# Macaron block: causal linear attention between two half-weighted feed-forward layers

A Trainium2 kernel in raw Bass, and a series of changes to it. Each change is traced through the code, then its result is given.

The kernel walks the tokens in blocks of `BLK` = 512, four tiles of 128, and its main loop over `j` overlaps the first feed-forward half of block `j + 2`, the attention of block `j` and the second half of block `j - 1`. The residual rows sit in a ring of `SLOTS` = 5 buffers that are loaded and stored by DMA. The tensor engine runs the transposes and matmuls, with many operands split into a high and a low part; the scalar, vector and Pool engines share activations, masks, statistics and adds. Attention keeps a running state `S` and a running key sum `z4`, and divides `qT` by the denominator through `den`, `rec`, `spread` and `qnorm`. Every order between engines comes from `then_inc` and `e.wait_ge`, where `Waits` leaves out a wait whose value was already passed, and `spot` maps each product passed to `give` to one of seven of the eight PSUM banks.

## The inputs

The reference program's inputs, by name, type and shape:

~~~text
L0_attn_x: float32 [16, 1024, 512]
L0_attn_w_attn: float32 [512, 1536]
L0_attn_w_proj: float32 [512, 512]
L0_ffn_Win: float32 [512, 64]
L0_ffn_bin_: float32 [64]
L0_ffn_W1: float32 [64, 16]
L0_ffn_b1: float32 [64, 16]
L0_ffn_W2: float32 [64, 16]
L0_ffn_b2: float32 [64]
L0_ffn_Wout: float32 [64, 512]
L0_ffn_bout: float32 [512]
~~~

## The kernel

This version passes the check below. Parts that the changes do not touch are left out, as marked.

~~~python
from contextlib import ExitStack
import concourse.bass as bass
from concourse import mybir
F32 = mybir.dt.float32
F32R = mybir.dt.float32r
ALU = mybir.AluOpType
ACT = mybir.ActivationFunctionType
P = 128
TILES = 4
BLK = P * TILES
SLOTS = 5
D = 32
KC = 4
M = 64
INNER = 16
HB = BLK // 2
LN_EPS, EPS = 1e-5, 1e-6
L1, L3, L2 = 0, 1, 2
QPOS = {0: 1, 1: 2, 3: 3, 2: 4}
class Waits:
    def __init__(self, eng):
        self.eng, self.passed = eng, {}
    def wait_ge(self, sem, value):
        if value > self.passed.get(id(sem), 0):
            self.passed[id(sem)] = value
            self.eng.wait_ge(sem, value)
def f32(ap):
    return ap.bitcast(F32)
def macaron_kernel(nc, x, w_attn, w_proj, Win, bin_, W1, b1, W2, b2, Wout, bout, out):
    B, T, C = x.shape
    NB = B * T // BLK
    PER = T // BLK
# ... lines 33 to 36 left out
    with ctx:
        def sb(name, shape, dt=F32):
            return ctx.enter_context(nc.sbuf_tensor(name, shape, dt))
        def sem(name):
            return ctx.enter_context(nc.semaphore(name))
# ... lines 42 to 46 left out
        ident, tri = sb("ident", [P, P]), sb("tri", [P, P])
        heads_of, chans_of = sb("heads_of", [P, 4, D]), sb("chans_of", [P, 4, P])
        w1c, b1c, w2c = sb("w1c", [P, INNER]), sb("b1c", [P, INNER]), sb("w2c", [P, INNER])
        binc, b2c = sb("binc", [P, 1]), sb("b2c", [P, 1])
# ... lines 51 to 53 left out
        xh, xl = sb("xh", [P, KC, BLK], F32R), sb("xl", [P, KC, BLK], F32R)
        qT, kT = sb("qT", [P, 4, BLK]), sb("kT", [P, 4, BLK])
        v = sb("v", [P, TILES, C])
        A = sb("A", [P, 4, 4, P])
        ktok = [sb(f"ktok{i}", [P, C]) for i in range(2)]
        S = sb("S", [P, 4, P])
# ... lines 60 to 65 left out
        z4 = sb("z4", [P, 4, BLK])
        rden = sb("rden", [P, P])
        zc = sb("zc", [P, 4])
        st = sb("st", [P, 3, TILES, 6])
# ... lines 70 to 72 left out
        bank = [ctx.enter_context(nc.psum_tensor(f"bank{i}", [P, 512], F32)) for i in range(8)]
        NUM = 4
# ... lines 75 to 77 left out
        s_wa = [sem(f"s_wa{n}") for n in range(3)]
        s_const, s_whi, s_wlo, s_walo = (sem(f"s_{n}") for n in ("const", "whi", "wlo", "walo"))
        s_mbout, s_hbout = sem("s_mbout"), sem("s_hbout")
        s_bn, s_ag, s_ve, s_pw, s_nmr, s_xn = ([sem(f"s_{n}{i}") for i in range(3)]
# ... lines 82 to 87 left out
        s_p, s_relu, s_exp, s_elu = ([sem(f"s_{n}{i}") for i in range(2)] for n in ("p", "relu", "exp", "elu"))
        s_scan, s_zc, s_zq, s_den, s_rd, s_rec, s_rb, s_qn = (
            sem(f"s_{n}") for n in ("scan", "zc", "zq", "den", "rd", "rec", "rb", "qn"))
        s_pv, s_v, s_kt, s_ktok = (sem(f"s_{n}") for n in ("pv", "v", "kt", "ktok"))
# ... lines 92 to 95 left out
        def mid(j):
            return 0 <= j < NB
        def last(j):
            return 0 <= j - 1 < NB
        def pre(j):
            return 0 <= j and j + 2 < NB
        def nxt(j):
            return 0 <= j and j + 1 < NB
        def nth_read(b, t):
            return 7 * (b // PER) + TILES * (b % PER) + t
        def nth_update(b, t):
            return 7 * (b // PER) + TILES * (b % PER) + t + 1
        def updates(b, t):
            return not (b % PER == PER - 1 and t == TILES - 1)
        def reads_none(b, t):
            return b % PER == 0 and t == 0
        def hid(j, i):
            return 16 * (j + 1) + i + 1
        def gat(j, s):
            return 2 * (j + 1) + s + 1
        EARLY, LATE = (0, 1, 2, 3, 5, 6, 7), (5, 6, 7)
        def emptied(kind, b, i):
            if kind == "bout":
                return s_hbout, 1
            if kind in ("q", "k"):
                return s_elu[kind == "k"], 4 * b + (QPOS[i] if kind == "q" else i + 1)
            if kind in ("c0", "c1"):
                return s_ylf[kind == "c1"], 4 * b + i + 1
# ... lines 124 to 127 left out
            if kind == "den":
                return s_rd, b + 1
            return {"rb": s_qn, "v": s_v, "key": s_ktok, "xT": s_xTl, "y": s_x2}[kind], 4 * b + i + 1
        spot, came = {}, {}
        def give(ring, products):
            for n, (kind, b, i) in enumerate(products):
                k = ring[n % len(ring)]
                spot[kind, b, i] = k, came.get(k)
                came[k] = emptied(kind, b, i)
# ... lines 137 to 139 left out
        for j in range(NB + 2):
            def there(*products):
                return [(kind, b, i) for kind, b, i in products
                        if 0 <= b < NB and not (kind in ("c1", "o1") and b < 2) and not (kind == "xT" and b == 0)
                        and not (kind == "up" and not updates(b, i))]
# ... lines 145 to 156 left out
            if mid(j):
                for h in range(4):
                    came[h] = s_am[h] if h % 2 else s_ac[h // 2], 4 * j + TILES
        win_st = ffr[0][:, 0, :].rearrange("p (k m) -> p k m", k=KC)
        wo_st = z4[:, 0, :]
        wa_st = [qT, kT, v]
        wp_st = A[:, :, :, :].rearrange("p h g n -> p h (g n)")
        WALO = {1: 1, 0: 2, 2: 3}
        ALL_SMALL = 16 * 10
# ... lines 166 to 169 left out
            def load(b):
                s = b % SLOTS
                if b >= SLOTS:
                    e.wait_ge(s_st[s], 16 * (b // SLOTS))
                eng.dma_start(res[s][:, :, :], xv[b]).then_inc(s_ld[s], 16)
# ... lines 175 to 189 left out
            eng.dma_start(wp_st, w_proj.rearrange("(k p) n -> p k n", p=P)).then_inc(s_wp, 16)
            load(2)
            load(3)
            load(4)
            for b in range(NB):
                e.wait_ge(s_fadd[0], 4 * b + TILES)
                s = b % SLOTS
                eng.dma_start(ov[b], res[s][:, :, :]).then_inc(s_st[s], 16)
                if b + SLOTS < NB:
                    load(b + SLOTS)
            for b in range(NB - SLOTS, NB):
                e.wait_ge(s_st[b % SLOTS], 16 * (b // SLOTS + 1))
        @block.gpsimd
        def _(eng):
            e = Waits(eng)
            eng.memset(ident[:, :], 0.0).then_inc(s_const, 1)
            eng.memset(tri[:, :], 1.0).then_inc(s_const, 1)
            eng.memset(heads_of[:, :, :], 0.0).then_inc(s_const, 1)
            eng.memset(S[:, :, :], 0.0).then_inc(s_const, 1)
            eng.memset(mhalf[:, :], -0.5).then_inc(s_const, 1)
            e.wait_ge(s_const, 1)
            eng.affine_select(out=ident[:, :], in_=ident[:, :], compare_op=ALU.not_equal, fill=1.0,
                              base=0, pattern=[[-1, P]], channel_multiplier=1).then_inc(s_const, 1)
            e.wait_ge(s_const, 2)
            eng.affine_select(out=tri[:, :], in_=tri[:, :], compare_op=ALU.is_ge, fill=0.0,
                              base=0, pattern=[[1, P]], channel_multiplier=-1).then_inc(s_const, 1)
            eng.memset(chans_of[:, :, :], 0.0).then_inc(s_const, 1)
            for g in range(4):
                for h in range(4):
                    e.wait_ge(s_const, 8 + 4 * g + h)
                    eng.memset(heads_of[D * h:D * h + D, g, 4 * g + h:4 * g + h + 1], 1.0).then_inc(s_const, 1)
            for t in range(TILES):
                e.wait_ge(s_const, 24 + t)
                eng.affine_select(out=chans_of[:, :, :].rearrange("p g (h d) -> p g h d", h=4),
                                  in_=chans_of[:, :, :].rearrange("p g (h d) -> p g h d", h=4),
                                  compare_op=ALU.not_equal, fill=1.0, base=-D * t,
                                  pattern=[[-4, 4], [-1, 4], [0, D]], channel_multiplier=1).then_inc(s_const, 1)
            def rstds(n, b):
                e.wait_ge(s_ag[n], 4 * b + TILES)
                e.wait_ge(s_xn[n], 4 * b)
                eng.tensor_scalar(nmr[:, n, :], mv[:, n, :, 1], LN_EPS, None, ALU.add).then_inc(s_ve[n], 1)
                e.wait_ge(s_ve[n], b + 1)
                eng.tensor_tensor(rstd[:, n, :], nmr[:, n, :], mhalf[:, :], ALU.pow).then_inc(s_pw[n], 1)
            def weights_lo(n):
                if n == "p":
                    e.wait_ge(s_whi, 6)
                    eng.tensor_tensor(wp_l[:, :, :], wp_st, f32(wp_h[:, :, :]), ALU.subtract).then_inc(s_walo, 1)
                else:
                    w = slice(n * C, n * C + C)
                    e.wait_ge(s_whi, 2 + WALO[n])
                    eng.tensor_tensor(wa_l[:, :, w], wa_st[n][:, :, :], f32(wa_h[:, :, w]), ALU.subtract).then_inc(s_walo, 1)
            def bias(half, b, t):
                n = L1 if half else L3
                e.wait_ge(s_xn[n], 4 * b + TILES)
                e.wait_ge(s_hbout, 1)
                r = res[b % SLOTS]
                eng.tensor_tensor(r[:, t, :], r[:, t, :], hbout[:, :], ALU.add).then_inc(s_bias[half], 1)
            def zsum(b, g):
                z = z4[:, g, :]
                e.wait_ge(s_scan, 4 * b + g + 1)
                e.wait_ge(s_elu[0], 4 * b + QPOS[g])
                eng.tensor_copy(zc[:, g:g + 1], z[:, BLK - 1:BLK]).then_inc(s_zc, 1)
                e.wait_ge(s_zc, 4 * b + g + 1)
                eng.tensor_tensor(z, qT[:, g, :], z, ALU.mult).then_inc(s_zq, 1)
            def mask(b, t, h):
                e.wait_ge(s_const, 8)
                e.wait_ge(s_ac[h // 2], 4 * b + t + 1)
                eng.tensor_tensor(A[:, h, :, :], A[:, h, :, :], tri[:, :].unsqueeze(1).to_broadcast([P, 4, P]),
                                  ALU.mult).then_inc(s_am[h], 1)
            rstds(L1, 0)
            rstds(L1, 1)
# ... lines 261 to 307 left out
        def _(eng):
            e = Waits(eng)
            def copy(dst, src, done):
                eng.activation(dst, src, ACT.Copy).then_inc(done, 1)
# ... lines 312 to 327 left out
            def chunk(half, b, c):
                o = c % 2
                e.wait_ge(s_ch[half], 4 * b + c + 1)
                if c >= 2:
                    e.wait_ge(s_fi[half], 4 * b + c - 1)
                elif half == 1 and b >= 2:
                    e.wait_ge(s_fi[0], 4 * (b - 3) + c + 3)
                    e.wait_ge(s_po, 4 * (b - 2))
                elif half == 1 and b == 1:
                    e.wait_ge(s_fi[1], c + 3)
                elif half == 0:
                    e.wait_ge(s_po, 4 * b + c + 3)
                copy(yh[o][:, :, :], bank[spot[f"c{half}", b, c][0]][:, :].rearrange("p (g t) -> p g t", g=4), s_yhf[half])
            def ff_shift(half, b):
                e.wait_ge(s_fi[half], 4 * b + 4)
                e.wait_ge(s_small, ALL_SMALL)
                e.wait_ge(s_fs[0], 2 * b if half == 0 else 2 * (b - 2))
                e.wait_ge(s_fs[1], 2 * b if half else 2 * min(b + 3, NB) - (0 if b + 3 > NB else 2))
                for s in range(2):
                    here, there_ = slice(M * s, M * s + M), slice(M - M * s, 2 * M - M * s)
                    w = slice(HB * s, HB * s + HB)
                    eng.activation(fft[here, :], bank[NUM][there_, w], ACT.Identity,
                                   bias=binc[there_, 0:1]).then_inc(s_ft[half], 1)
            def hidden(j, i, lo, hi):
                if i == 0:
                    if hi == 2:
                        e.wait_ge(s_fs[1], 2 * (j + 2) + 2)
                    if lo == 0:
                        e.wait_ge(s_fs[0], 2 * (j - 1) + 2)
                e.wait_ge(s_hm, hid(j, i) - 2)
                eng.activation(ffr[i % 2][:, lo:hi, :], ffs[:, lo:hi, :], ACT.Relu,
                               bias=b1c[:, i:i + 1], scale=w1c[:, i:i + 1]).then_inc(s_hr, 1)
            def gates(j, lo, hi):
                for s in range(2):
                    here = slice(M * s, M * s + M)
                    e.wait_ge(s_hm, hid(j, 15))
                    e.wait_ge(s_fo[1], 4 * min(j + 2, NB))
                    e.wait_ge(s_fo[0], 4 * (j - 1))
                    copy(gate[here, lo:hi, s, :], acc[here, lo:hi, :], s_gh)
            def channels(b, t):
                e.wait_ge(s_xT, 4 * b + t + 1)
                e.wait_ge(s_pv, 4 * b)
                src = bank[spot["xT", b, t][0]][:, :].rearrange("p (c t) -> p c t", c=KC)
                copy(xh[:, :, t * P:t * P + P], src, s_xTh)
            def project(b, which, g):
                dst = (qT, kT)[which]
                k = spot["qk"[which], b, g][0]
                n = 4 * b + (g + 1 if which else QPOS[g])
                e.wait_ge(s_p[which], n)
                e.wait_ge(s_walo, WALO[which])
                e.wait_ge(s_kt, 4 * b)
                eng.activation(dst[:, g, :], bank[k][:, :], ACT.Relu, scale=-1.0).then_inc(s_relu[which], 1)
                e.wait_ge(s_relu[which], n)
                eng.activation(dst[:, g, :], dst[:, g, :], ACT.Exp, scale=-1.0).then_inc(s_exp[which], 1)
            def values(b, t):
                e.wait_ge(s_pv, 4 * b + t + 1)
                e.wait_ge(s_walo, WALO[2])
                if b:
                    if updates(b - 1, t):
                        e.wait_ge(s_up, nth_update(b - 1, t))
                    else:
                        e.wait_ge(s_num, 4 * (b - 1) + t + 1)
                copy(v[:, t, :], bank[spot["v", b, t][0]][:, :], s_v)
            def key(b, t):
                e.wait_ge(s_kt, 4 * b + t + 1)
                if b or t >= 2:
                    pb, pt = (b, t - 2) if t >= 2 else (b - 1, t + 2)
                    e.wait_ge(s_up, nth_update(pb, pt) if updates(pb, pt) else nth_update(pb, pt - 2))
                copy(ktok[t % 2][:, :], bank[spot["key", b, t][0]][:, :], s_ktok)
            def score(b, t, h):
                e.wait_ge(s_num, 4 * b + t)
                e.wait_ge(s_walo, 4)
                e.wait_ge(s_sc[h], 4 * b + t + 1)
                copy(A[:, h, :, :], bank[h][:, :].rearrange("p (g i) -> p g i", g=4), s_ac[h // 2])
            def ysplit(b, t):
                o = t % 2
                e.wait_ge(s_num, 4 * b + t + 1)
                if t >= 2:
                    e.wait_ge(s_po, 4 * b + t - 1)
                else:
                    e.wait_ge(s_fi[0], 4 * (b - 1) + t + 3)
                    e.wait_ge(s_fi[1], min(4 * (b + 2) + t + 3, 4 * NB))
                    e.wait_ge(s_po, 4 * b)
                copy(yh[o][:, :, :], bank[NUM][:, :].rearrange("p (g i) -> p g i", g=4), s_yh)
            e.wait_ge(s_win, 16)
            copy(win[:, :, 0:M], win_st, s_whi)
            e.wait_ge(s_wo, 32)
            copy(wo_h[:, :], wo_st, s_whi)
            e.wait_ge(s_mbout, 1)
            eng.activation(hbout[:, :], bank[spot["bout", 0, 0][0]][:, :], ACT.Copy, scale=0.5).then_inc(s_hbout, 1)
            for b in range(2):
                for t in range(TILES):
# ... lines 420 to 425 left out
                for s in range(2):
                    here, there_ = slice(M * s, M * s + M), slice(M - M * s, 2 * M - M * s)
                    w = slice(HB * s, HB * s + HB)
                    eng.activation(fft[here, :], bank[NUM][there_, w], ACT.Identity,
                                   bias=binc[there_, 0:1]).then_inc(s_ft[1], 1)
            e.wait_ge(s_wa[1], 16)
# ... lines 432 to 451 left out
            for j in range(NB + 2):
                lo, hi = (0 if last(j) else 1), (2 if pre(j) else 1)
                ff = last(j) or pre(j)
                def hid_all(*which):
                    for i in which:
                        if ff:
                            hidden(j, i, lo, hi)
# ... lines 459 to 560 left out
        def _(eng):
            e = Waits(eng)
            def stats(n, b, t):
# ... lines 564 to 570 left out
                if t == TILES - 1:
                    e.wait_ge(s_pw[n], b + 1)
                    e.wait_ge(s_ag[n], 4 * b + TILES)
                    eng.scalar_tensor_tensor(nmr[:, n, :], mv[:, n, :, 0], -1.0, rstd[:, n, :],
                                             ALU.mult, ALU.mult).then_inc(s_nmr[n], 1)
            def stats_of_sum(n, b, t):
                e.wait_ge(s_x2 if n == L3 else s_fadd[1], 4 * b + t + 1)
                stats(n, b, t)
            def lo_part(dst, src, hi, done):
                eng.tensor_tensor(dst, src, f32(hi), ALU.subtract).then_inc(done, 1)
            def chunk(half, b, c):
                o = c % 2
                e.wait_ge(s_yhf[half], 4 * b + c + 1)
                if c >= 2:
                    e.wait_ge(s_fi[half], 4 * b + c - 1)
                lo_part(yl[o][:, :, :], bank[spot[f"c{half}", b, c][0]][:, :].rearrange("p (g t) -> p g t", g=4),
                        yh[o][:, :, :], s_ylf[half])
            def ff_add(half, b):
                e.wait_ge(s_ft[half], 2 * b + 2)
                for s in range(2):
                    here, w = slice(M * s, M * s + M), slice(HB * s, HB * s + HB)
                    if half and b >= 2:
                        e.wait_ge(s_hr, hid(b - 3, 15))
                    if not half:
                        e.wait_ge(s_hr, hid(b, 15))
                    eng.tensor_tensor(ffs[here, 1 if half == 1 and b != 0 else 0, :], bank[NUM][here, w], fft[here, :],
                                      ALU.add).then_inc(s_fs[half], 1)
            def hidden(j, i, lo, hi):
                r = ffr[i % 2]
                e.wait_ge(s_hr, hid(j, i))
                if i == 0:
                    e.wait_ge(s_small, ALL_SMALL)
                    e.wait_ge(s_gl, gat(j - 1, 1))
                    eng.tensor_scalar(acc[:, lo:hi, :], r[:, lo:hi, :], w2c[:, 0:1], b2c[:, 0:1],
                                      ALU.mult, ALU.add).then_inc(s_hm, 1)
                else:
                    e.wait_ge(s_hm, hid(j, i) - 1)
                    eng.scalar_tensor_tensor(acc[:, lo:hi, :], r[:, lo:hi, :], w2c[:, i:i + 1], acc[:, lo:hi, :],
                                             ALU.mult, ALU.add).then_inc(s_hm, 1)
            def gates(j, lo, hi):
                for s in range(2):
                    here, there_ = slice(M * s, M * s + M), slice(M - M * s, 2 * M - M * s)
                    e.wait_ge(s_gh, gat(j, s))
                    e.wait_ge(s_hm, hid(j, 15))
                    lo_part(gate[there_, lo:hi, s, :], acc[here, lo:hi, :], gate[here, lo:hi, s, :], s_gl)
            def ff_out(half, b, t):
                r = res[b % SLOTS]
                e.wait_ge(s_fo[half], 4 * b + t + 1)
                e.wait_ge(s_bias[half], 4 * b + t + 1)
                eng.scalar_tensor_tensor(r[:, t, :], bank[spot[f"o{half}", b, t][0]][:, :], 0.5, r[:, t, :],
                                         ALU.mult, ALU.add).then_inc(s_fadd[half], 1)
            def channels(b, t):
                e.wait_ge(s_xTh, 4 * b + t + 1)
                w = slice(t * P, t * P + P)
                lo_part(xl[:, :, w], bank[spot["xT", b, t][0]][:, :].rearrange("p (c t) -> p c t", c=KC),
                        xh[:, :, w], s_xTl)
            def project(b, which, g):
                dst = (qT, kT)[which]
                n = 4 * b + (g + 1 if which else QPOS[g])
                e.wait_ge(s_exp[which], n)
                eng.scalar_tensor_tensor(dst[:, g, :], bank[spot["qk"[which], b, g][0]][:, :], 0.0, dst[:, g, :],
                                         ALU.max, ALU.add).then_inc(s_elu[which], 1)
            def zsum(b, g):
                first = b % PER == 0
                e.wait_ge(s_elu[1], 4 * b + g + 1)
                e.wait_ge(s_den, b)
                e.wait_ge(s_wlo, 2)
                e.wait_ge(s_mbout, 1)
                if not first:
                    e.wait_ge(s_zc, 4 * (b - 1) + g + 1)
                eng.tensor_tensor_scan(z4[:, g, :], kT[:, g, :], kT[:, g, :], 0.0 if first else zc[:, g:g + 1],
                                       ALU.add, ALU.bypass).then_inc(s_scan, 1)
            def rec(b):
                e.wait_ge(s_den, b + 1)
                e.wait_ge(s_rb, b)
                eng.tensor_scalar(rden[:, :], bank[spot["den", b, 0][0]][:, 0:P], EPS, None, ALU.add).then_inc(s_rd, 1)
                e.wait_ge(s_rd, b + 1)
                eng.reciprocal(rden[:, :], rden[:, :]).then_inc(s_rec, 1)
            def qnorm(b, t):
                w = slice(t * P, t * P + P)
                e.wait_ge(s_rb, b + 1)
                eng.tensor_tensor(qT[:, :, w], bank[t][:, :].rearrange("p (g i) -> p g i", g=4), qT[:, :, w],
                                  ALU.mult).then_inc(s_qn, 1)
            def mask(b, t, h):
                e.wait_ge(s_const, 8)
                e.wait_ge(s_num, 4 * b + t)
                e.wait_ge(s_walo, 4)
                e.wait_ge(s_sc[h], 4 * b + t + 1)
                eng.tensor_tensor(A[:, h, :, :], bank[h][:, :].rearrange("p (g i) -> p g i", g=4),
                                  tri[:, :].unsqueeze(1).to_broadcast([P, 4, P]), ALU.mult).then_inc(s_am[h], 1)
            def ysplit(b, t):
                o = t % 2
                e.wait_ge(s_yh, 4 * b + t + 1)
                lo_part(yl[o][:, :, :], bank[NUM][:, :].rearrange("p (g i) -> p g i", g=4), yh[o][:, :, :], s_yl)
            def update(b, t):
                src = bank[spot["up", b, t][0]][:, 0:P].rearrange("p (g n) -> p g n", g=4)
                e.wait_ge(s_up, nth_update(b, t))
                e.wait_ge(s_const, 4)
                e.wait_ge(s_qS, nth_read(b, t))
                e.wait_ge(s_S, nth_update(b, t) - 1)
                for h in range(4):
                    d = slice(D * h, D * h + D)
                    if reads_none(b, t):
                        op = eng.tensor_copy(S[d, :, d], src[d, :, :])
                    else:
                        op = eng.tensor_tensor(S[d, :, d], src[d, :, :], S[d, :, d], ALU.add)
                    if h == 3:
                        op.then_inc(s_S, 1)
            def outer(b, t):
                r = res[b % SLOTS]
                e.wait_ge(s_po, 4 * b + t + 1)
                eng.tensor_tensor(r[:, t, :], bank[spot["y", b, t][0]][:, :], r[:, t, :], ALU.add).then_inc(s_x2, 1)
                stats_of_sum(L3, b, t)
            e.wait_ge(s_whi, 1)
# ... lines 685 to 706 left out
            for j in range(NB + 2):
                lo, hi = (0 if last(j) else 1), (2 if pre(j) else 1)
                ff = last(j) or pre(j)
                def hid_all(*which):
                    for i in which:
                        if ff:
                            hidden(j, i, lo, hi)
# ... lines 714 to 729 left out
                if last(j):
                    chunk(0, j - 1, 1)
                if mid(j):
                    project(j, 1, 2)
                    zsum(j, 1)
                    project(j, 0, 3)
                if last(j):
                    chunk(0, j - 1, 2)
                if last(j):
                    chunk(0, j - 1, 3)
                if mid(j):
                    project(j, 0, 2)
                    zsum(j, 2)
                if last(j):
                    ff_add(0, j - 1)
                if mid(j):
                    project(j, 1, 3)
                    zsum(j, 3)
                if pre(j):
                    chunk(1, j + 2, 0)
                    chunk(1, j + 2, 1)
                if mid(j):
                    rec(j)
                if pre(j):
                    chunk(1, j + 2, 2)
                    chunk(1, j + 2, 3)
                if mid(j):
                    for t in range(TILES):
                        qnorm(j, t)
                if pre(j):
                    ff_add(1, j + 2)
                if 0 <= j - 2 < NB:
                    ff_out(0, j - 2, 2)
                hid_all(0, 1, 2)
                if mid(j):
                    mask(j, 0, 3)
                    mask(j, 0, 1)
                hid_all(3)
                if nxt(j):
                    channels(j + 1, 0)
                hid_all(4, 5)
                if nxt(j):
                    channels(j + 1, 1)
                if mid(j):
                    update(j, 0)
                hid_all(6)
                if mid(j):
                    mask(j, 1, 1)
                hid_all(7)
                if mid(j):
                    ysplit(j, 0)
                    mask(j, 1, 3)
                if 0 <= j - 2 < NB:
                    ff_out(0, j - 2, 3)
                if nxt(j):
                    channels(j + 1, 2)
# ... lines 786 to 831 left out
        def _(eng):
            e = Waits(eng)
            def take(kind, b, i):
                k, ready = spot[kind, b, i]
                if ready:
                    e.wait_ge(*ready)
                return bank[k]
            def split3(o, pairs, first=True, final=True):
                n = 3 * len(pairs)
                i = 0
                for lh, ll, rh, rl in pairs:
                    for l, r in ((lh, rh), (lh, rl), (ll, rh)):
                        i += 1
                        op = eng.matmul(o, l, r, start=first and i == 1, stop=final and i == n)
                return op
            def chunk(half, b, c):
                n = L1 if half else L3
                o = take(f"c{half}", b, c)
                e.wait_ge(s_const, 7)
                for t in range(TILES):
                    e.wait_ge(s_xn[n], 4 * b + t + 1)
                    op = eng.transpose(o[:, t * P:t * P + P], xhat[t][:, c * P:c * P + P], ident[:, :])
                op.then_inc(s_ch[half], 1)
            def ff_in(half, b, c):
                o = c % 2
                if c == 0:
                    if half == 0:
                        e.wait_ge(s_yl, 4 * (b + 1))
                    elif b >= 2:
                        e.wait_ge(s_fs[0], 2 * (b - 2))
                        e.wait_ge(s_yl, 4 * (b - 2))
                    else:
                        e.wait_ge(s_fs[1], 2 * b)
                    if half == 0 and b + 2 > NB - 1:
                        e.wait_ge(s_fs[0], 2 * b)
                e.wait_ge(s_wlo, 1)
                e.wait_ge(s_ylf[half], 4 * b + c + 1)
                eng.matmul(bank[NUM][:, :], win[:, c, :], yh[o][:, :, :].rearrange("p g t -> p (g t)"),
                           start=c == 0, stop=False)
                eng.matmul(bank[NUM][:, :], win[:, c, :], yl[o][:, :, :].rearrange("p g t -> p (g t)"),
                           start=False, stop=c == KC - 1).then_inc(s_fi[half], 1)
            def ff_out(half, b, t, of):
                o = take(f"o{half}", b, t)
                e.wait_ge(s_gl, gat(of, 1))
                e.wait_ge(s_wlo, 2)
                s, w = t // 2, slice(t % 2 * P, t % 2 * P + P)
                side = 1 if half == 1 and b != 0 else 0
                eng.matmul(o[:, :], gate[:, side, s, w], wo_h[:, :], start=True, stop=False)
                eng.matmul(o[:, :], gate[:, side, s, w], wo_l[:, :], start=False, stop=True).then_inc(s_fo[half], 1)
            def channels(b, t):
                o = take("xT", b, t)
                e.wait_ge(s_xn[L2], 4 * b + t + 1)
                e.wait_ge(s_const, 7)
                for c in range(KC):
                    op = eng.transpose(o[:, c * P:c * P + P], xhat[t][:, c * P:c * P + P], ident[:, :])
                op.then_inc(s_xT, 1)
            def project(b, which, g):
                o = take("qk"[which], b, g)
                col = which * C + g * P
                e.wait_ge(s_walo, WALO[which])
                e.wait_ge(s_xTl, 4 * b + TILES)
                split3(o[:, :], [(wa_h[:, c, col:col + P], wa_l[:, c, col:col + P], xh[:, c, :], xl[:, c, :])
                                 for c in range(KC)]).then_inc(s_p[which], 1)
            def den(b):
                o = take("den", b, 0)
                e.wait_ge(s_const, 24)
                for g in range(4):
                    e.wait_ge(s_zq, 4 * b + g + 1)
                    for t in range(TILES):
                        op = eng.matmul(o[D * t:D * t + D, 0:P], heads_of[:, g, :], z4[:, g, t * P:t * P + P],
                                        start=g == 0, stop=g == 3)
                op.then_inc(s_den, 1)
            def spread(b):
                for g in range(4):
                    take("rb", b, g)
                e.wait_ge(s_rec, b + 1)
                e.wait_ge(s_const, 28)
                for g in range(4):
                    for t in range(TILES):
                        d = slice(D * t, D * t + D)
                        op = eng.matmul(bank[t][:, g * P:g * P + P], chans_of[d, g, :], rden[d, :], start=True, stop=True)
                op.then_inc(s_rb, 1)
            def values(b, t, part):
                o = take("v", b, t) if part == 0 else bank[spot["v", b, t][0]]
                w = slice(t * P, t * P + P)
                e.wait_ge(s_walo, WALO[2])
                op = split3(o[:, :], [(xh[:, c, w], xl[:, c, w], wa_h[:, c, 2 * C:], wa_l[:, c, 2 * C:])
                                      for c in (2 * part, 2 * part + 1)], part == 0, part == 1)
                if part:
                    op.then_inc(s_pv, 1)
            def key(b, t):
                o = take("key", b, t)
                e.wait_ge(s_elu[1], 4 * b + 4)
                e.wait_ge(s_const, 7)
                w = slice(t * P, t * P + P)
                for g in range(4):
                    op = eng.transpose(o[:, g * P:g * P + P], kT[:, g, w], ident[:, :])
                op.then_inc(s_kt, 1)
            def scores(b, t, part):
                w = slice(t * P, t * P + P)
                heads = (0, 1) if part < 2 else (2, 3)
                if part % 2 == 0:
                    for h in heads:
                        if t == 0:
                            if before_scores[b][h]:
                                e.wait_ge(*before_scores[b][h])
                        else:
                            e.wait_ge(s_am[h] if h % 2 else s_ac[h // 2], 4 * b + t)
                e.wait_ge(s_qn, 4 * b + t + 1)
                for g in ((0, 1), (2, 3))[part % 2]:
                    for h in heads:
                        d = slice(D * h, D * h + D)
                        op = eng.matmul(bank[h][:, g * P:g * P + P], kT[d, g, w], qT[d, g, w], start=True, stop=True)
                        if g == 3:
                            op.then_inc(s_sc[h], 1)
            def attend(b, t):
                w = slice(t * P, t * P + P)
                num = bank[NUM]
                first = reads_none(b, t)
                if t:
                    e.wait_ge(s_yl, 4 * b + t)
                else:
                    e.wait_ge(s_fs[0], 2 * b)
                    e.wait_ge(s_fs[1], min(2 * (b + 2) + 2, 2 * NB))
                    e.wait_ge(s_yl, 4 * b)
                if not first:
                    pb, pt = (b, t - 1) if t else (b - 1, TILES - 1)
                    e.wait_ge(s_S, nth_update(pb, pt))
                    for g in range(4):
                        op = eng.matmul(num[:, g * P:g * P + P], S[:, g, :], qT[:, g, w], start=g == 0, stop=False,
                                        skip_group_check=True)
                    op.then_inc(s_qS, 1)
                for h in range(4):
                    e.wait_ge(s_am[h], 4 * b + t + 1)
                e.wait_ge(s_v, 4 * b + t + 1)
                for g in range(4):
                    for h in range(4):
                        d = slice(D * h, D * h + D)
                        op = eng.matmul(num[d, g * P:g * P + P], v[:, t, (4 * g + h) * D:(4 * g + h + 1) * D], A[:, h, g, :],
                                        start=first and g == 0, stop=True, skip_group_check=True)
                op.then_inc(s_num, 1)
            def update(b, t):
                o = take("up", b, t)
                e.wait_ge(s_ktok, 4 * b + t + 1)
                e.wait_ge(s_v, 4 * b + t + 1)
                for g in range(4):
                    for h in range(4):
                        d, n = slice(D * h, D * h + D), slice(g * P + D * h, g * P + D * h + D)
                        op = eng.matmul(o[d, g * D:g * D + D], ktok[t % 2][:, n], v[:, t, n], start=True, stop=True)
                op.then_inc(s_up, 1)
            def outer(b, t, part):
                o = take("y", b, t) if part == 0 else bank[spot["y", b, t][0]]
                i = t % 2
                e.wait_ge(s_yl, 4 * b + t + 1)
                e.wait_ge(s_walo, 4)
                op = split3(o[:, :], [(yh[i][:, g, :], yl[i][:, g, :], wp_h[:, g, :], wp_l[:, g, :])
                                      for g in (2 * part, 2 * part + 1)], part == 0, part == 1)
                if part:
                    op.then_inc(s_po, 1)
            e.wait_ge(s_bout, 16)
            e.wait_ge(s_const, 7)
            o = take("bout", 0, 0)
            eng.matmul(o[:, :], tri[0:1, :], z4[0:1, 1, :], start=True, stop=True).then_inc(s_mbout, 1)
            for b in range(2):
                for c in range(KC):
# ... lines 997 to 1121 left out
_INS = ["L0_attn_x", "L0_attn_w_attn", "L0_attn_w_proj", "L0_ffn_Win", "L0_ffn_bin_", "L0_ffn_W1", "L0_ffn_b1",
        "L0_ffn_W2", "L0_ffn_b2", "L0_ffn_Wout", "L0_ffn_bout"]
_OUTS = [((16, 1024, 512), "float32")]
def kernel(**inputs):
# ... lines 1126 to 1131 left out
    for name in _INS:
        a = _np.ascontiguousarray(inputs[name])
        arrays[f"in_{name}_dram"] = a
        args.append(nc.dram_tensor(f"in_{name}_dram", a.shape, _mybir.dt.from_np(a.dtype), kind="ExternalInput").ap())
    for i, (shape, dtype) in enumerate(_OUTS):
        dt = _mybir.dt.from_np(_np.dtype(dtype))
        args.append(nc.dram_tensor(f"out_{i}_dram", shape, dt, kind="ExternalOutput").ap())
# ... lines 1139 to 1142 left out
~~~

## The check

Each version is built for the chip and then run in the instruction-level simulator with its race detector on. The run must end, and the outputs must be finite and agree with the reference within bounds. A version can fail by a data race (a PSUM bank conflict among them), a semaphore race, a deadlock, NaN or inf, wrong values, a read of memory that it has not written, or a refusal by the build. The simulator fills memory that was never written with NaN and refuses most reads of bytes that still belong to an earlier tile.

## Change 1, to the kernel above

~~~diff
--- before.py
+++ after.py
@@ -214,12 +214,12 @@
             eng.affine_select(out=tri[:, :], in_=tri[:, :], compare_op=ALU.is_ge, fill=0.0,
                               base=0, pattern=[[1, P]], channel_multiplier=-1).then_inc(s_const, 1)
             eng.memset(chans_of[:, :, :], 0.0).then_inc(s_const, 1)
+            e.wait_ge(s_const, 3)
             for g in range(4):
                 for h in range(4):
-                    e.wait_ge(s_const, 8 + 4 * g + h)
                     eng.memset(heads_of[D * h:D * h + D, g, 4 * g + h:4 * g + h + 1], 1.0).then_inc(s_const, 1)
             for t in range(TILES):
-                e.wait_ge(s_const, 24 + t)
+                e.wait_ge(s_const, 8 if t == 0 else 23 + t)
                 eng.affine_select(out=chans_of[:, :, :].rearrange("p g (h d) -> p g h d", h=4),
                                   in_=chans_of[:, :, :].rearrange("p g (h d) -> p g h d", h=4),
                                   compare_op=ALU.not_equal, fill=1.0, base=-D * t,
~~~

The change replaces the per-step waits before the sixteen `heads_of` memsets with one wait on `s_const` at 3, and lowers the values the four `affine_select` calls on `chans_of` wait for. Two things are to be checked: whether the `heads_of` memsets follow its zero fill and touch disjoint elements, and whether each `affine_select` on `chans_of` waits for the previous write of `chans_of`.

`s_const` counts Pool's writes in queue order: `ident` 1, `tri` 2, the zero fill of `heads_of` 3, `S` 4, `mhalf` 5, two selects 6 and 7, the memset of `chans_of` 8. So `e.wait_ge(s_const, 3)` follows the zero fill, and the sixteen memsets touch disjoint elements, partitions `D * h:D * h + D` at column `4 * g + h`.

Those memsets add 9 to 24. The select for `t` = 0 waits at 8, after the `chans_of` memset. The next three wait at 24, 25 and 26, each one short of the previous select's 25, 26 and 27.

An earlier pair already breaks. By the Trainium skill's GPSIMD page, a Q7 core starts the next instruction once its own share is done. Shares of 16 partitions count from an instruction's first partition, so core 2 zeroes `chans_of` on partitions 32-47, while the `heads_of` memset with `h` = 1 gives those partitions to core 0. No wait at 8 separates them, so two cores can write one 16-partition group together: a data race.

Verdict: it fails with a data race.

Result: the version failed with a data race.

~~~text
RaceCondition: Serialization hazard (Pool instruction with Q7 core 2 writing SBUF partitions 32-47 then Pool instruction with Q7 core 0 writing SBUF partitions 32-47): the earlier instruction is Pool instruction #13 and engine Pool is only synchronized with Pool instructions through #7 when the current instruction issues; two Q7 cores both reading, or both writing, the same 16 SBUF partitions at the same time can corrupt data and hang the Pool engine (seen on trn2 hardware). Make the Pool engine wait for the earlier instruction's completion before it issues the current one.
Earlier instruction:
I-211 :  PL Memset out=[dt.float32@chans_of_set:[[512, 128], [1, 512]]] mode=Const constant=0  update:S[s_const]++1
Current instruction:
[cut]
~~~

## Change 2, to the kernel above

~~~diff
--- before.py
+++ after.py
@@ -754,8 +754,8 @@
                     chunk(1, j + 2, 2)
                     chunk(1, j + 2, 3)
                 if mid(j):
-                    for t in range(TILES):
-                        qnorm(j, t)
+                    for g in range(4):
+                        qnorm(j, g)
                 if pre(j):
                     ff_add(1, j + 2)
                 if 0 <= j - 2 < NB:
@@ -894,7 +894,7 @@
                                  for c in range(KC)]).then_inc(s_p[which], 1)
             def den(b):
                 o = take("den", b, 0)
-                e.wait_ge(s_const, 24)
+                e.wait_ge(s_const, 25)
                 for g in range(4):
                     e.wait_ge(s_zq, 4 * b + g + 1)
                     for t in range(TILES):
~~~

The change renames the vector loop variable that is passed to `qnorm` from `t` to `g`, and raises the `s_const` value `den` waits for from 24 to 25. Two things are to be checked: whether `qnorm` and `spread` agree on the layout of banks 0 to 3, and whether `s_const` reaches 25 without depending on `den` and covers every write of `heads_of`.

`spread` writes `bank[t][:, g * P:g * P + P]` from `rden[d, :]` with `d = slice(D * t, D * t + D)`, so bank `t` holds tile `t` with its four groups side by side. `qnorm(b, t)` views `bank[t]` as `"p (g i) -> p g i"` and multiplies it into `qT[:, :, w]`, where `w` covers tile `t`. The body is unchanged, and the caller's `g` runs over 0 to 3 as `range(TILES)` did, so the argument still selects a tile. `e.wait_ge(s_rb, b + 1)` holds the reads until the last of the sixteen matmuls has signalled. The layouts agree.

On Pool, eight increments precede the `heads_of` memsets, and these bring `s_const` to 24. The first select on `chans_of` waits at 24 and adds the 25th. Every Pool wait up to that select is on `s_const` itself, raised by Pool alone, so nothing there depends on `den`. Because the 25th increment is issued only after 24 is reached, a wait at 25 covers all sixteen memsets of `heads_of`, the stationary operand.

Verdict: it passes the check.

Result: the version passed the check.

## Change 3, to the kernel above

~~~diff
--- before.py
+++ after.py
@@ -937,7 +937,7 @@
                                 e.wait_ge(*before_scores[b][h])
                         else:
                             e.wait_ge(s_am[h] if h % 2 else s_ac[h // 2], 4 * b + t)
-                e.wait_ge(s_qn, 4 * b + t + 1)
+                e.wait_ge(s_qn, 4 * b + 4)
                 for g in ((0, 1), (2, 3))[part % 2]:
                     for h in heads:
                         d = slice(D * h, D * h + D)
~~~

The change makes every `scores` call wait for `s_qn` at `4 * b + 4` instead of `4 * b + t + 1`. Two things are to be checked: whether the vector engine can issue all four `qnorm` calls of a block before it needs any result of that block's `scores`, and whether `s_qn` reaches exactly `4 * b + 4` once all of `qT` is normalised.

The vector loop calls `qnorm(j, t)` for `t` = 0 to 3 with nothing between the calls. Each waits only on `e.wait_ge(s_rb, b + 1)`, and `spread` raises `s_rb` once per block, on the last of its sixteen matmuls. Once the first call can issue, the other three can as well, with no further event from the tensor engine. `mask(j, 0, 3)`, which waits on `s_sc`, stands after them. The wait at `4 * b + 1` in `scores` for tile 0 already needed that same `s_rb`, so the larger value adds no dependence that could close a circle.

Each `qnorm` adds one to `s_qn`, four per block. Blocks 0 to `b - 1` leave it at `4 * b`, and the calls of block `b` take it to `4 * b + 1` through `4 * b + 4`. The four writes cover all 512 columns of `qT`, so the value is reached exactly when the block is normalised. It is at least `4 * b + t + 1` for every `t` up to 3, so each read of `qT[d, g, w]` remains ordered.

Verdict: it passes the check.

Result: the version passed the check.

## Change 4, on top of change 3

~~~diff
--- before.py
+++ after.py
@@ -646,11 +646,9 @@
                 eng.tensor_scalar(rden[:, :], bank[spot["den", b, 0][0]][:, 0:P], EPS, None, ALU.add).then_inc(s_rd, 1)
                 e.wait_ge(s_rd, b + 1)
                 eng.reciprocal(rden[:, :], rden[:, :]).then_inc(s_rec, 1)
-            def qnorm(b, t):
-                w = slice(t * P, t * P + P)
+            def qnorm(b, g):
                 e.wait_ge(s_rb, b + 1)
-                eng.tensor_tensor(qT[:, :, w], bank[t][:, :].rearrange("p (g i) -> p g i", g=4), qT[:, :, w],
-                                  ALU.mult).then_inc(s_qn, 1)
+                eng.tensor_tensor(qT[:, g, :], bank[g][:, :], qT[:, g, :], ALU.mult).then_inc(s_qn, 1)
             def mask(b, t, h):
                 e.wait_ge(s_const, 8)
                 e.wait_ge(s_num, 4 * b + t)
@@ -754,8 +752,8 @@
                     chunk(1, j + 2, 2)
                     chunk(1, j + 2, 3)
                 if mid(j):
-                    for t in range(TILES):
-                        qnorm(j, t)
+                    for g in range(4):
+                        qnorm(j, g)
                 if pre(j):
                     ff_add(1, j + 2)
                 if 0 <= j - 2 < NB:
@@ -906,10 +904,10 @@
                     take("rb", b, g)
                 e.wait_ge(s_rec, b + 1)
                 e.wait_ge(s_const, 28)
-                for g in range(4):
+                for i in range(4):
                     for t in range(TILES):
-                        d = slice(D * t, D * t + D)
-                        op = eng.matmul(bank[t][:, g * P:g * P + P], chans_of[d, g, :], rden[d, :], start=True, stop=True)
+                        g, d = (t + i) % 4, slice(D * t, D * t + D)
+                        op = eng.matmul(bank[g][:, t * P:t * P + P], chans_of[d, g, :], rden[d, :], start=True, stop=True)
                 op.then_inc(s_rb, 1)
             def values(b, t, part):
                 o = take("v", b, t) if part == 0 else bank[spot["v", b, t][0]]
~~~

The change makes `qnorm` work on one head group over all tokens instead of one token tile, and reorders `spread` so each bank holds one group. Two things are to be checked: whether `spread` puts each group and tile where `qnorm` reads it, with concurrent row groups in different banks, and whether `scores` reads `qT` only after all four `qnorm` writes.

`spread` now writes `bank[g][:, t * P:t * P + P]` from `chans_of[d, g, :]` and `rden[d, :]`, and `qnorm` multiplies `bank[g][:, :]` into `qT[:, g, :]`. Both put tile `t` of group `g` at the same 128 columns, so the layout agrees. The row group is set by `d`, partitions `D * t` onward. Within one `i`, `g = (t + i) % 4` gives four different banks. Across `i` it does not: `i` = 0, `t` = 1 writes bank 1 from rows 32-63, and three matmuls later `i` = 1, `t` = 0 writes bank 1 from rows 0-31.

Both outputs span all 128 partitions and 128 columns, and no semaphore wait stands between them. The Trainium skill's PSUM page says that different row tiles cannot access one bank at the same time and that software must order them; at four or more columns the collision is a hardware error. In the version it starts from, bank `t` received row group `t` only.

`scores` waits at `4 * b + 4`, after all four `qnorm` writes, so that place holds; the bank conflict in `spread` comes before it.

Verdict: it fails with a data race.

Result: the version failed with a data race.

~~~text
PsumBankConflict: PSUM bank conflict (core 0): PE WRITE(bank1) and the earlier PE WRITE(bank1) both use PSUM bank 1, partitions 0-31, and nothing orders them: the earlier instruction is PE instruction #243 and engine PE is only synchronized with PE instructions through #241. PSUM collision: two Tensor Engine matmuls from different row tiles (stationary operands at SBUF partitions 32 and 0, tiling mode 32x128) write the same PSUM bank quadrant (partitions 0-127 and 0-127) without ordering. The PE array runs different row tiles of one tiling mode concurrently; on trn2 this is NRT error 1004 (PSUM_COLLISION) at 4 or more fp32 columns per matmul and silently wrong sums at 1-2 columns. Order the two with a semaphore wait, or put them on different banks. (neuron-cc's scheduler fences such pairs, in a pass concourse does not run; Tile serializes the accesses to each PSUM bank.)
[cut]
~~~
